# A change to a kernel

A Trainium2 kernel in raw Bass. Each change is traced through the code before it is run; then its result is given, and at the end why.

## The inputs

The reference program's inputs, by name, type and shape:

~~~text
x: float32 [16, 256, 512]
ctx_1024: float32 [16, 256, 512]
g_xattn: float32 [1]
g_ffn: float32 [1]
L0_xattn_Wq: float32 [512, 512]
L0_xattn_Wkv: float32 [512, 1024]
L0_ffn_gate_w: float32 [512, 8]
L0_ffn_gate_b: float32 [8]
L0_ffn_w1: float32 [8, 512, 512]
L0_ffn_b1: float32 [8, 512]
L0_ffn_w2: float32 [8, 512, 512]
L0_ffn_b2: float32 [8, 512]
L0_ffn_w3: float32 [8, 512, 512]
L0_ffn_b3: float32 [8, 512]
~~~

## The kernel

This version passes the check below. Parts that the changes do not touch are left out, as marked.

~~~python
from contextlib import ExitStack
import numpy as np
import concourse.bass as bass
from concourse import mybir
F32 = mybir.dt.float32
F32R = mybir.dt.float32r
I32 = mybir.dt.int32
U32 = mybir.dt.uint32
BF16 = mybir.dt.bfloat16
ALU = mybir.AluOpType
ACT = mybir.ActivationFunctionType
AX_X = mybir.AxisListType.X
P = 128
B, S, D, E = 16, 256, 512, 8
TOK = B * S
# ... lines 16 to 28 stand in the diff
SCALE = 1.0 / float(np.sqrt(D))
def need(eng, sem, value):
    if not isinstance(value, int) or value > 0:
        eng.wait_ge(sem, value)
def exists(m, count):
    return not isinstance(m, int) or 0 <= m < count
def pipeline(eng, body, first, loop_first, loop_end, end):
    assert (loop_end - loop_first) % 2 == 0
    for i in range(first, loop_first):
# ... lines 38 to 44 left out
AHEAD = 4
# ... lines 46 to 52 left out
    for left in range(AHEAD, 0, -1):
        body(tiles - left, left)
def has_tile(ahead, left):
    return ahead < left
def flamingo_block(nc, x, x_t, ctx_t, g_xattn, g_ffn, wq_t, wk_t, wv, gate_w, gate_b,
# ... lines 58 to 61 left out
    slot_pair = nc.dram_tensor("slot_pair", (NSLOT, 2), U32).ap()
    w_dram = [w1, w2, w3]
    b_dram = [b1, b2, b3]
    with ExitStack() as ctx:
        def sem(name):
            return ctx.enter_context(nc.semaphore(name))
        def alloc(stack, name, shape, dt):
            return stack.enter_context(nc.sbuf_tensor(name, shape, dt))
        ident = alloc(ctx, "ident", [P, P], F32)
        tri = alloc(ctx, "tri", [P, P], F32)
        ones = alloc(ctx, "ones", [P, P], F32)
        tg_attn = alloc(ctx, "tg_attn", [P, 1], F32)
        tg_ffn = alloc(ctx, "tg_ffn", [P, 1], F32)
        g_raw = alloc(ctx, "g_raw", [P, 2], F32)
        wq_mean = alloc(ctx, "wq_mean", [P, DC, 2], F32)
# ... lines 77 to 82 stand in the diff
        tokall = alloc(ctx, "tokall", [P, B * RC], U32)
        base = alloc(ctx, "base", [P, RC, E], F32)
        table = alloc(ctx, "table", [P, NT, 2], I32)
        extra = alloc(ctx, "extra", [P, 1], I32)
        tile_onehot = alloc(ctx, "tile_onehot", [P, E, NT], F32)
        part = alloc(ctx, "part", [P, DC], F32)
        v_add = alloc(ctx, "v_add", [P, E, DC], F32)
        v_sum = alloc(ctx, "v_sum", [P, E, DC], F32)
        ind24 = alloc(ctx, "ind24", [3 * E, TOK], BF16)
# ... lines 92 to 101 left out
        with ExitStack() as ph:
# ... lines 103 to 109 left out
            qa_hi = alloc(ph, "qa_hi", [P, DC, S], F32R)
            qa_lo = alloc(ph, "qa_lo", [P, DC, S], F32R)
            v_hi = alloc(ph, "v_hi", [P, RC, D], F32R)
            v_lo = alloc(ph, "v_lo", [P, RC, D], F32R)
            pexp = alloc(ph, "pexp", [P, RC, S], F32)
            pt_hi = alloc(ph, "pt_hi", [P, RC, S], F32R)
            pt_lo = alloc(ph, "pt_lo", [P, RC, S], F32R)
            xt_raw = alloc(ph, "xt_raw", [P, DC, S], F32)
            xt_hi = alloc(ph, "xt_hi", [P, DC, S], F32R)
# ... lines 119 to 124 stand in the diff
            st1 = alloc(ph, "st1", [P, RC, 6], F32)
            mv1 = alloc(ph, "mv1", [P, RC, 2], F32)
            rn1 = alloc(ph, "rn1", [P, 4, RC], F32)
# ... lines 128 to 145 left out
            topf = alloc(ph, "topf", [P, RC, TOPK], F32)
            oh = alloc(ph, "oh", [P, RC, TOPK, E], F32)
            ind3 = alloc(ph, "ind3", [P, RC, 3, E], F32)
            full = alloc(ph, "full", [P, RC, E], F32)
            prod = alloc(ph, "prod", [P, RC, TOPK, E], F32)
            pos = alloc(ph, "pos", [P, RC, TOPK], F32)
# ... lines 152 to 158 stand in the diff
            le = alloc(ph, "le", [P, NT, E - 1], F32)
            lep = alloc(ph, "lep", [P, NT, E - 1], F32)
            tile_e = alloc(ph, "tile_e", [P, NT], F32)
            tile_prev = alloc(ph, "tile_prev", [P, NT], F32)
            row1 = alloc(ph, "row1", [P, NT], F32)
            row2 = alloc(ph, "row2", [P, NT], F32)
            row3 = alloc(ph, "row3", [P, NT], F32)
# ... lines 166 to 174 stand in the diff
            w_lo0 = alloc(ph, "w_lo0", [P, DC, D], F32R)
            w_raw.append(alloc(ph, "w_raw2", [P, DC, D], F32))
            w_hi1 = alloc(ph, "w_hi1", [P, DC, D], F32R)
# ... lines 178 to 195 stand in the diff
            vs_part = alloc(ph, "vs_part", [P, 2, E, DC], BF16)
            vs_rest = alloc(ph, "vs_rest", [P, E, DC], F32)
            v3 = alloc(ph, "v3", [P, DC, 3, E], F32)
            v_rows = alloc(ph, "v_rows", [P, 2, D], F32)
            v24 = alloc(ph, "v24", [3 * E, D], BF16)
        bank = [ctx.enter_context(nc.psum_tensor(f"bank{n}", [P, 512], F32)) for n in range(8)]
        bS = bank[0]
        bQ = [bank[1], bank[2]]
        bV = [bank[3], bank[4]]
# ... lines 205 to 213 stand in the diff
        R_PROB = bR[:, 256:256 + RC * E]
        R_RANK = bR[:, 288:288 + RC * E]
        R_TOT = bR[:, 304:304 + RC * E]
        s_iota = sem("s_iota")
        s_pool_const = sem("s_pool_const")
        s_conv = sem("s_conv")
# ... lines 220 to 235 left out
        xt_his, xt_los = sem("xt_his"), sem("xt_los")
        qa_done, qa_his, qa_los = sem("qa_done"), sem("qa_his"), sem("qa_los")
        sc_done, nbias_ready, exp_done = sem("sc_done"), sem("nbias_ready"), sem("exp_done")
        tp_done, pt_his, pt_los = sem("tp_done"), sem("pt_his"), sem("pt_los")
        v_done, v_his, v_los = sem("v_done"), sem("v_his"), sem("v_los")
        pv_done, coef_ready, x2_done, xn2_out = sem("pv_done"), sem("coef_ready"), sem("x2_done"), sem("xn2_out")
        tg_done, gt_his, gt_los = sem("tg_done"), sem("gt_his"), sem("gt_los")
        gate_done, gmax_ready, gexp_done, probs_ready = sem("gate_done"), sem("gmax_ready"), sem("gexp_done"), sem("probs_ready")
# ... lines 244 to 248 left out
        b_in = [sem(f"b_in{n}") for n in range(3)]
        w_his = [sem(f"w_his{n}") for n in range(3)]
        w_los = [sem(f"w_los{n}") for n in range(3)]
        idx_in, wb_in, gathered = sem("idx_in"), sem("wb_in"), sem("gathered")
        te_done, et_his, et_los = sem("te_done"), sem("et_his"), sem("et_los")
        l_done = [sem(f"l_done{n}") for n in range(3)]
        relu_done = [sem(f"relu_done{n}") for n in range(2)]
        h_his = [sem(f"h_his{n}") for n in range(2)]
        h_los = [sem(f"h_los{n}") for n in range(2)]
        bn_step, gate_step = sem("bn_step"), sem("gate_step")
        tail_small, wsum_step, part_done = sem("tail_small"), sem("wsum_step"), sem("part_done")
# ... lines 260 to 264 left out
        waited = {name: sem(f"waited_{name}") for name in ("sp", "act", "pool", "dve", "pe")}
# ... lines 266 to 276 left out
        def _(sp):
# ... lines 278 to 281 left out
            sp.dma_start(g_raw[:, 0:1], g_xattn.rearrange("(a n) -> a n", a=1).broadcast_to([P, 1])).then_inc(s_small, 16)
            sp.dma_start(g_raw[:, 1:2], g_ffn.rearrange("(a n) -> a n", a=1).broadcast_to([P, 1])).then_inc(s_small, 16)
# ... lines 284 to 291 left out
            def store_xn2(m):
                need(sp, xn2_ready, RC * (m + 1))
                sp.dma_start(xn2_v[bass.ds(m, 1)].rearrange("a p c d -> p a c d"),
                             xn2[:].rearrange("p (a c) d -> p a c d", a=1)).then_inc(xn2_out, 16)
            def batch(b, parity):
                if exists(b + 1, B):
                    need(sp, c_los, b + 1)
                    sp.dma_start(c_raw[:], ctx_t[b + 1] if isinstance(b, int) else
                                 ctx_t[bass.ds(b + 1, 1)].rearrange("a p c s -> (a p) c s")).then_inc(c_in, 16)
# ... lines 301 to 309 left out
                if exists(b + 2, B) and not (isinstance(b, int) and b + 2 == 0):
                    need(sp, xt_los, b + 2)
                    sp.dma_start(xt_raw[:], x_t[b + 2] if isinstance(b, int) else
                                 x_t[bass.ds(b + 2, 1)].rearrange("a p c s -> (a p) c s")).then_inc(xt_in, 16)
# ... lines 314 to 330 left out
            def load_b(n, m):
                if n < 2:
                    need(sp, relu_done[n], DC * m)
                else:
                    need(sp, part_done, m)
                wait_alone(sp, "sp")
                e = sp.value_load(table[0:1, bass.ds(m, 1), 0:1], min_val=0, max_val=E - 1)
                sp.dma_start(bias[n][:], b_dram[n][bass.ds(e, 1)].rearrange("a p c -> (a p) c")
                             ).then_inc(b_in[n], 16)
            def load_idx(m):
# ... lines 341 to 349 stand in the diff
                r = sp.value_load(table[0:1, bass.ds(m, 1), 1:2], min_val=0, max_val=NSLOT - TILE)
                sp.dma_start(wb[:].rearrange("p n a -> p (n a)").bitcast(U32),
                             slot_pair[bass.ds(r, TILE)].rearrange("(o n) a -> o (n a)", o=1).broadcast_to([P, 2 * TILE])
                             ).then_inc(wb_in, 16)
            sp.wait_ge(early_step, NEARLY)
            for n in range(2):
                sp.wait_ge(pair_sent[n], 16 * RC * TOPK * KNOWN // 2)
# ... lines 357 to 393 left out
            for n in range(NSEND):
                sp.wait_ge(pair_sent[n], 16 * RC * TOPK * sends_by_end(n))
# ... lines 396 to 403 left out
        def _(pool):
            pool.memset(zeros[:], 0.0).then_inc(s_zero, 1)
            pool.memset(ident[:], 0.0).then_inc(s_iota, 1)
# ... lines 407 to 415 left out
            pool.iota(iota_i[:], pattern=[[1, E]], base=0, channel_multiplier=0).then_inc(s_iota, 1)
            pool.iota(ebase_i[:], pattern=[[REGION, E]], base=0, channel_multiplier=0).then_inc(s_iota, 1)
            pool.iota(jidx_i[:], pattern=[[1, NT]], base=0, channel_multiplier=0).then_inc(s_iota, 1)
            pool.iota(tokall[:], pattern=[[P, B * RC]], base=0, channel_multiplier=1).then_inc(s_iota, 1)
            pool.wait_ge(s_pool_const, 5)
            def inverse_deviation(mv, rn, done, m):
                wait_alone(pool, "pool")
                pool.tensor_scalar(rn[:, 0, :], mv[:, :, 1], EPS, None, ALU.add).then_inc(done, 1)
# ... lines 424 to 427 left out
            def norm1_scale(m):
# ... lines 429 to 431 left out
                pool.tensor_scalar(rn1[:, 2, :], rn1[:, 1, :], SCALE, None, ALU.mult).then_inc(ln1_small, 1)
                pool.tensor_scalar(rn1[:, 3, :], rn1[:, 1, :], -SCALE, None, ALU.mult).then_inc(ln1_small, 1)
            def norm2_scale(m):
# ... lines 435 to 437 left out
                pool.tensor_scalar(rn2[:, 2, :], mv2[:, :, 0], -1.0, None, ALU.mult).then_inc(ln2_small, 1)
                pool.wait_ge(ln2_small, 4 * m + 3)
                pool.tensor_tensor(rn2[:, 3, :], rn2[:, 2, :], rn2[:, 1, :], ALU.mult).then_inc(ln2_small, 1)
            def context_low(m):
                need(pool, c_his, m + 1)
                pool.tensor_tensor(c_lo[:], c_raw[:], c_hi[:].bitcast(F32), ALU.subtract).then_inc(c_los, 1)
# ... lines 444 to 452 left out
            def batch(b, parity):
# ... lines 454 to 456 left out
                elif exists(b + 1, B):
                    norm1_scale(b + 1)
                    context_low(b + 1)
                if isinstance(b, int) and b == KNOWN + 2:
                    gather(0)
                if exists(b - 2, B):
                    send_pairs(b - 2, parity)
# ... lines 464 to 484 stand in the diff
            send_pairs(B - 3, (B - 3) % 2)
            norm2_scale(B - 1)
            h_low(0, 0)
# ... lines 488 to 504 left out
            pool.wait_ge(xn2_out, 16 * B)
            tile_pipeline(pool, tile, tiles)
            for n in range(3, B * RC, 4):
                pool.wait_ge(res_copied, n // 4 + 1)
                row = x_all[:, n // RC, n % RC]
                pool.tensor_tensor(row, v_rows[:, (n // 4) % 2], row, ALU.add).then_inc(res_pool, 1)
        @block.scalar
        def _(act):
# ... lines 513 to 531 left out
            def pt_high(m):
                need(act, tp_done, m + 1)
                act.activation(pt_hi[:], bS[:].rearrange("p (c s) -> p c s", c=RC), ACT.Copy).then_inc(pt_his, 1)
            def gt_high(m):
# ... lines 536 to 542 stand in the diff
                for k in range(2):
                    need(act, qa_done, 2 * m + k + 1)
                    act.activation(qa_hi[:, 2 * k:2 * k + 2], bQ[k][:].rearrange("p (c s) -> p c s", c=2),
                                   ACT.Copy).then_inc(qa_his, 1)
            def gate_exp(m):
                need(act, gmax_ready, 2 * (m + 1))
                act.activation(gexp[:], logit[:], ACT.Exp, bias=gmax[:, 1:2], accum_out=gsum[:, 0:1]
# ... lines 550 to 577 left out
            for n in range(DC):
                act.wait_ge(s_wq_mean, n + 1)
                act.activation(wq_raw[:, n], wq_raw[:, n], ACT.Identity, bias=wq_mean[:, n, 1:2]).then_inc(s_wq_c, 1)
# ... lines 581 to 592 left out
            act.activation(gw[:, :, 0:E], gw_raw[:], ACT.Copy).then_inc(s_gw_hi, 1)
            pipeline(act, batch, *BATCHES)
            def split_w(n, m):
# ... lines 596 to 614 stand in the diff
            v_high(B - 1)
            pt_high(B - 1)
            gt_high(B - 2)
            et_high(0)
# ... lines 619 to 626 stand in the diff
            split_w(2, 0)
            relu(1, 0)
            gate_exp(B - 1)
            split_w(1, 1)
            relu(0, 1)
            split_w(0, 2)
            et_high(2)
            def tile(j, left):
                if has_tile(0, left):
# ... lines 636 to 645 left out
            for n in range(3, B * RC, 4):
                act.wait_ge(o_done, n + 1)
                need(act, res_pool, n // 4 - 1)
                act.activation(v_rows[:, (n // 4) % 2], bank[n % 8][:], ACT.Copy).then_inc(res_copied, 1)
        @block.vector
        def _(dve):
            dve.wait_ge(s_iota, 6)
            dve.tensor_copy(iota_e[:], iota_i[:]).then_inc(s_conv, 1)
# ... lines 654 to 663 stand in the diff
                    dve.bn_stats(st[:, c], x_all[:, bass.ds(src_batch, 1), c].rearrange("p a d -> p (a d)")
                                 ).then_inc(bn_step, 1)
                dve.wait_ge(bn_step, step_sem_base + RC)
# ... lines 667 to 669 left out
            def low(dst, src, hi, done):
                dve.tensor_tensor(dst, src, hi.bitcast(F32), ALU.subtract).then_inc(done, 1)
            def two(bk):
                return bk[:].rearrange("p (c s) -> p c s", c=2)
            def exp_bias(m):
# ... lines 675 to 679 left out
                dve.tensor_tensor(nbias[:], smax[:], rn1[:, 3, :], ALU.mult).then_inc(nbias_ready, 1)
# ... lines 681 to 684 left out
            def xt_low(m):
                need(dve, xt_his, m + 1)
                low(xt_lo[:], xt_raw[:], xt_hi[:], xt_los)
            def v_pt_low(m):
                for k in range(RC):
                    need(dve, v_his, 2 * m + k + 1)
                    low(v_lo[:, k], bV[k][:], v_hi[:, k], v_los)
                need(dve, pt_his, m + 1)
                low(pt_lo[:], two(bS), pt_hi[:], pt_los)
# ... lines 694 to 700 stand in the diff
                dve.tensor_copy(ind24[:, bass.ds(m * S, S)], R_IND).then_inc(slot_step, 1)
                dve.tensor_tensor(base[:, 1], base[:, 0], R_TOT[:, 0:E], ALU.add).then_inc(slot_step, 1)
                dve.wait_ge(slot_step, NSTEP * m + 2)
                dve.tensor_tensor(full[:].rearrange("p c e -> p (c e)"), R_RANK,
                                  base[:].rearrange("p c e -> p (c e)"), ALU.add).then_inc(slot_step, 1)
                dve.wait_ge(slot_step, NSTEP * m + 3)
                dve.tensor_tensor(base[:, 0], base[:, 1], R_TOT[:, E:2 * E], ALU.add).then_inc(slot_step, 1)
                dve.tensor_tensor(prod[:], oh[:], full[:].unsqueeze(2).broadcast_to([P, RC, TOPK, E]), ALU.mult
                                  ).then_inc(slot_step, 1)
                dve.wait_ge(slot_step, NSTEP * m + 5)
                dve.tensor_reduce(pos[:], prod[:], AX_X, ALU.add).then_inc(slot_step, 1)
# ... lines 712 to 718 left out
                dve.tensor_copy(both[:, :, :, 1].bitcast(F32), top[:, :, 0:TOPK]).then_inc(slot_step, 1)
# ... lines 720 to 723 left out
            def gate_softmax(m):
                need(dve, gate_done, m + 1)
                dve.tensor_scalar(logit_low[:], R_LOGIT_LOW, gb[:, 0:1], None, ALU.add).then_inc(gate_step, 1)
                dve.wait_ge(gate_step, 3 * m + 1)
                dve.tensor_tensor(logit[:], R_LOGIT, logit_low[:], ALU.add).then_inc(gate_step, 1)
                dve.wait_ge(gate_step, 3 * m + 2)
                dve.tensor_reduce(gmax[:, 0:1], logit[:], AX_X, ALU.max).then_inc(gmax_ready, 1)
                dve.wait_ge(gmax_ready, 2 * m + 1)
                dve.tensor_scalar(gmax[:, 1:2], gmax[:, 0:1], -1.0, None, ALU.mult).then_inc(gmax_ready, 1)
# ... lines 733 to 735 left out
                dve.tensor_scalar(probs[:], gexp[:], gsum[:, 1:2], None, ALU.mult).then_inc(probs_ready, 1)
            def attended(m):
# ... lines 738 to 740 left out
                dve.tensor_scalar(coef[:], rsum[:], tg_attn[:, 0:1], None, ALU.mult).then_inc(coef_ready, 1)
                dve.wait_ge(coef_ready, 2 * m + 2)
                for c in range(RC):
                    row = x_all[:, bass.ds(m, 1), c].rearrange("p a d -> p (a d)")
                    need(dve, pv_done, 2 * m + c + 1)
                    dve.scalar_tensor_tensor(out=row, in0=bV[c][:], scalar=coef[:, c:c + 1], in1=row,
                                             op0=ALU.mult, op1=ALU.add).then_inc(x2_done, 1)
                dve.wait_ge(x2_done, 2 * m + 2)
                need(dve, ln2_small, 4 * m)
                stats(m, st2, mv2, ln2_stat, bn_before(m, False))
            def two_best(m):
# ... lines 752 to 762 left out
                dve.tensor_copy(topf[:], topi[:, :, 0:TOPK]).then_inc(top_step, 1)
# ... lines 764 to 769 left out
                for r in range(3):
                    dve.tensor_tensor(ind3[:, :, r], oh[:, :, 0], oh[:, :, 1], ALU.add).then_inc(top_step, 1)
# ... lines 772 to 798 left out
            def tile_list(do, first, n, passed):
                do(dve.tensor_tensor_scan(cum[:], onesE[:], ntile[:], 0.0, ALU.mult, ALU.add))
                do(dve.tensor_tensor(le[:, 0:n], cum[:, 0:E - 1].unsqueeze(1).broadcast_to([P, n, E - 1]),
                                     jidx[:, 0:n].unsqueeze(2).broadcast_to([P, n, E - 1]), ALU.is_le))
                do(dve.tensor_reduce(tile_e[:, first:first + n], le[:, 0:n], AX_X, ALU.add))
                do(dve.tensor_tensor(lep[:, 0:n], le[:, 0:n],
# ... lines 805 to 810 stand in the diff
                do(dve.scalar_tensor_tensor(out=row3[:, 0:n], in0=tile_e[:, rows], scalar=float(REGION),
                                            in1=row2[:, 0:n], op0=ALU.mult, op1=ALU.add))
                do(dve.tensor_copy(table[:, rows, 0], tile_e[:, rows]))
                do(dve.tensor_copy(table[:, rows, 1], row3[:, 0:n]))
                do(dve.tensor_tensor(tile_onehot[:, :, rows], tile_e[:, rows].unsqueeze(1).broadcast_to([P, E, n]),
                                     iota_e[:].unsqueeze(2).broadcast_to([P, E, n]), ALU.is_equal))
            def early_table():
# ... lines 818 to 827 stand in the diff
                step = [0]
# ... lines 829 to 838 stand in the diff
                do(dve.tensor_scalar(row1[:, 0:NT - EARLY], row1[:, 0:NT - EARLY], before[:, 0:1], None, ALU.add))
                do(dve.tensor_scalar(extra[:], cum[:, E - 1:E], float(NT_MIN - EARLY), None, ALU.subtract))
                write_table(do, EARLY, NT - EARLY)
            def bn_before(m, first_norm):
                if first_norm:
                    seconds = m - 1 if not isinstance(m, int) else max(0, m - 1)
                    return RC * (m + seconds)
                firsts = m + 2 if not isinstance(m, int) else min(B, m + 2)
                return RC * (m + firsts)
            def wq_minus_mean(n):
                dve.wait_ge(s_wq_in[n], 16)
                dve.tensor_reduce(wq_mean[:, n, 0:1], wq_raw[:, n], AX_X, ALU.add).then_inc(s_wq_sum, 1)
                dve.wait_ge(s_wq_sum, n + 1)
                dve.tensor_scalar(wq_mean[:, n, 1:2], wq_mean[:, n, 0:1], -1.0 / D, None, ALU.mult).then_inc(s_wq_mean, 1)
# ... lines 853 to 863 left out
            for n in range(DC):
                dve.wait_ge(a_his, n + 1)
                low(a_lo[:, n], bA[n][:], a_hi[:, n], a_los)
            dve.wait_ge(s_wv_hi, 1)
            low(wv_lo[:], wv_raw[:], wv_hi[:], s_wv_lo)
            dve.wait_ge(s_gw_hi, 1)
            low(gw[:, :, GLO:GLO + E], gw_raw[:], gw[:, :, 0:E], s_gw_lo)
            dve.wait_ge(s_tanh, 2)
            pipeline(dve, batch, *BATCHES)
            def w_low(n, m):
                dve.wait_ge(w_his[n], m + 1)
# ... lines 875 to 888 stand in the diff
                dve.tensor_reduce(wsum[:], wb[:, :, 1], AX_X, ALU.add).then_inc(wsum_step, 1)
                dve.wait_ge(wsum_step, 2 * m + 2)
# ... lines 891 to 900 stand in the diff
                need(dve, v_acc, 2 * m)
                dve.scalar_tensor_tensor(out=part[:], in0=bias[2][:], scalar=wsum[:, 0:1], in1=acc[:],
                                         op0=ALU.mult, op1=ALU.add).then_inc(part_done, 1)
                dve.wait_ge(part_done, m + 1)
                dve.tensor_tensor(v_add[:], part[:].unsqueeze(1).broadcast_to([P, E, DC]),
                                  tile_onehot[:, :, bass.ds(m, 1)].broadcast_to([P, E, DC]), ALU.mult
                                  ).then_inc(v_acc, 1)
                dve.wait_ge(v_acc, 2 * m + 1)
                dve.tensor_tensor(v_sum[:], v_sum[:], v_add[:], ALU.add).then_inc(v_acc, 1)
# ... lines 910 to 943 left out
            def tile(j, left):
                if has_tile(0, left):
                    w_low(2, j)
                    h_high(1, j)
                if has_tile(1, left):
                    w_low(1, j + 1)
                    h_high(0, j + 1)
                if has_tile(2, left):
# ... lines 952 to 958 stand in the diff
            def vlink(ins):
                vstep[0] += 1
                ins.then_inc(v_step, 1)
                dve.wait_ge(v_step, vstep[0])
            dve.wait_ge(v_acc, 2 * tiles)
            vlink(dve.tensor_scalar(vs[:], v_sum[:], tg_ffn[:, 0:1], None, ALU.mult))
            vlink(dve.tensor_copy(vs_part[:, 0], vs[:]))
            vlink(dve.tensor_tensor(vs_rest[:], vs[:], vs_part[:, 0], ALU.subtract))
# ... lines 967 to 974 left out
            dve.tensor_copy(v24[:], bank[0][0:3 * E, :]).then_inc(v24_ready, 1)
            for n in range(B * RC):
                if n % 4 != 3:
                    dve.wait_ge(o_done, n + 1)
                    row = x_all[:, n // RC, n % RC]
                    dve.tensor_tensor(row, bank[n % 8][:], row, ALU.add).then_inc(res_dve, 1)
        @block.tensor
        def _(pe):
            def split_product(out_ap, left, right, done=None):
                n = len(left[0])
                for i in range(n):
                    lh, ll, rh, rl = left[0][i], left[1][i], right[0][i], right[1][i]
                    pe.matmul(out_ap, lh, rh, start=(i == 0), stop=False)
                    pe.matmul(out_ap, lh, rl, start=False, stop=False)
                    last = pe.matmul(out_ap, ll, rh, start=False, stop=(i == n - 1))
                if done is not None:
                    last.then_inc(done, 1)
# ... lines 992 to 994 left out
            def transpose_rows(src, banks, done):
                for dc in range(DC):
                    for c in range(RC):
                        last = pe.transpose(banks[dc // 2][:, (dc % 2) * S + c * P:(dc % 2) * S + (c + 1) * P],
                                            src[:, c, dc * P:(dc + 1) * P], ident[:])
                    if dc % 2 == 1:
                        last.then_inc(done, 1)
            for c in range(DC):
                pe.wait_ge(s_wq_lo, c + 1)
                pe.wait_ge(s_wk_lo, c + 1)
                for n in range(DC):
                    rows = slice(n * P, (n + 1) * P)
                    pe.matmul(bA[n][:], wq_hi[:, c, rows], wk_hi[:, c], start=(c == 0), stop=False)
                    pe.matmul(bA[n][:], wq_hi[:, c, rows], wk_lo[:, c], start=False, stop=False)
                    last = pe.matmul(bA[n][:], wq_lo[:, c, rows], wk_hi[:, c], start=False, stop=(c == DC - 1))
                    if c == DC - 1:
                        last.then_inc(a_mm, 1)
# ... lines 1012 to 1026 left out
            def ranks(m):
# ... lines 1028 to 1031 left out
                for c in range(RC):
                    last = pe.transpose(bR[0:3 * E, c * P:(c + 1) * P],
                                        ind3[:, c].rearrange("p r e -> p (r e)"), ident[:])
                last.then_inc(rank_done, 1)
            def pt_transposes(m):
                need(pe, exp_done, RC * (m + 1))
                for k in range(RC):
                    for c in range(RC):
                        last = pe.transpose(bS[:, k * S + c * P:k * S + (c + 1) * P],
                                            pexp[:, c, k * P:(k + 1) * P], ident[:])
                last.then_inc(tp_done, 1)
# ... lines 1043 to 1049 stand in the diff
                for n in range(DC):
                    split_product(bQ[n // 2][:, (n % 2) * S:(n % 2 + 1) * S], cols(a_hi, a_lo, n * P, P),
                                  cols(xt_hi, xt_lo, 0, S), qa_done if n % 2 == 1 else None)
            def gate_logits(m):
                if isinstance(m, int) and m == 0:
                    pe.wait_ge(s_gw_lo, 1)
                need(pe, gt_los, 2 * (m + 1))
# ... lines 1057 to 1060 left out
                for i in range(1, DC):
                    last = pe.matmul(bR[0:GLO + E, 0:S], gw[:, i], gt_hi[:, i], start=False, stop=(i == DC - 1))
                last.then_inc(gate_done, 1)
# ... lines 1064 to 1068 left out
            def gate_transposes(m):
                need(pe, probs_ready, m + 1)
                wait_alone(pe, "pe")
                for c in range(RC):
                    last = pe.transpose(R_PROB[:, c * E:(c + 1) * E], probs[:, c * P:(c + 1) * P],
                                        ident[0:E, 0:E])
                last.then_inc(pt8_done, 1)
            def batch(b, parity):
# ... lines 1077 to 1091 left out
                if isinstance(b, int) and b == BATCHES[0]:
                    values(0, 0)
                if exists(b - 1, B):
                    gate_logits(b - 1)
                if exists(b, B):
                    p_times_v(b)
            pipeline(pe, batch, *BATCHES)
# ... lines 1099 to 1127 stand in the diff
            def layer3_by_parts(m):
                need(pe, w_los[2], m + 1)
                need(pe, part_done, m)
                for i in range(DC):
# ... lines 1132 to 1148 stand in the diff
            ranks(B - 3)
            values(B - 1, 1)
# ... lines 1151 to 1158 stand in the diff
            layer1_half(0, 1)
            row_transposes(1)
            xn2_transposes(B - 1)
            ranks(B - 2)
            layer2_half(0, 0)
            gate_logits(B - 1)
            layer2_half(0, 1)
# ... lines 1166 to 1168 left out
            row_transposes(2)
            layer3_half(0, 0)
            ranks(B - 1)
            layer3_half(0, 1)
            def tile(j, left):
                if has_tile(0, left):
                    layer2_half(j, 0)
                    layer2_half(j, 1)
                if has_tile(1, left):
                    layer1_half(j + 1, 0)
                    layer1_half(j + 1, 1)
                if has_tile(2, left):
                    row_transposes(j + 2)
                if left == 1:
# ... lines 1183 to 1186 left out
            tile(1, AHEAD + 1)
            tile_pipeline(pe, tile, tiles_in_use(pe))
            pe.wait_ge(v_step, 1 + 7)
            for c in range(DC):
                last = pe.transpose(bank[0][0:3 * E, c * P:(c + 1) * P],
                                    v3[:, c].rearrange("p r e -> p (r e)"), ident[:])
            last.then_inc(vt_done, 1)
# ... lines 1194 to 1237 left out
~~~

## The check

Each version is built for the chip and then run in the instruction-level simulator with its race detector on. The run must end, and the outputs must be finite and agree with the reference within bounds. A version can fail by a data race, a semaphore race, a deadlock, NaN or inf, wrong values, a read of memory that it has not written, or a refusal by the build. The simulator fills memory that was never written with NaN and refuses most reads of bytes that still belong to an earlier tile. The race detector takes semaphore waits and drains, with what follows from them, as order. Queue order serves between TensorE's matmuls and transposes, except in the row-tile case below; on another engine it does not order a compute instruction's write after an earlier compute instruction's read, whatever the distance. It also counts as data races, when nothing orders them, two engines on one PSUM bank and 32-partition quadrant, reads included; two matmuls from different row tiles of one tiling mode into one bank and quadrant; and two Pool instructions in which different Q7 cores both read or both write the same 16 partitions, the cores being counted from each operand's start partition. A wait on an engine's compute instruction covers its earlier compute instructions. Most reads of SBUF or PSUM bytes last written under another tensor's name are refused, padding included.

## Change 1, to the kernel above

~~~diff
--- before.py
+++ after.py
@@ -16,13 +16,14 @@
 TOPK = 2
 DC = D // P
 RC = S // P
-TILE = 256
-TH = TILE // P
-EXPERTS_OWN = (DC * D + 6 * DC * TILE) * 4 + 224
-NT_MIN = TOK * TOPK // TILE
-NT = NT_MIN + E - 1
-TILE_SHIFT = TILE.bit_length() - 1
-REGION = TOK
+TILE = 352
+CHUNKS = [(a, min(P, TILE - a)) for a in range(0, TILE, P)]
+TH = len(CHUNKS)
+EXPERTS_OWN = (TH * D + DC * D + 3 * DC * TILE) * 4 + 224
+TILES_MAX = -(-TOK // TILE)
+NT_MIN = -(-TOK * TOPK // TILE)
+NT = (TOK * TOPK + E * (TILE - 1)) // TILE
+REGION = TILES_MAX * TILE
 NSLOT = E * REGION
 GLO = 32
 EPS = 1e-5
@@ -77,6 +78,7 @@
         iota_i = alloc(ctx, "iota_i", [P, E], I32)
         ebase_i = alloc(ctx, "ebase_i", [P, E], I32)
         jidx_i = alloc(ctx, "jidx_i", [P, NT], I32)
+        thr = alloc(ctx, "thr", [P, TILES_MAX], F32)
         iota_e = alloc(ctx, "iota_e", [P, E], F32)
         ebase = alloc(ctx, "ebase", [P, E], F32)
         jidx = alloc(ctx, "jidx", [P, NT], F32)
@@ -119,6 +121,9 @@
             xt_lo = alloc(ph, "xt_lo", [P, DC, S], F32R)
             zeros = alloc(ph, "zeros", [P, NSLOT // P], F32)
             alloc(ph, "experts_own_room", [P, EXPERTS_OWN // 4 - NSLOT // P], F32)
+            gt_hi = alloc(ph, "gt_hi", [P, DC, S], F32R)
+            gt_lo = alloc(ph, "gt_lo", [P, DC, S], F32R)
+            xn2 = alloc(ph, "xn2", [P, RC, D], F32)
             gw_raw = alloc(ph, "gw_raw", [P, DC, E], F32)
             gw = alloc(ph, "gw", [P, DC, GLO + E], F32R)
             gb = alloc(ph, "gb", [E, 1], F32)
@@ -152,7 +157,7 @@
             slot_u = alloc(ph, "slot_u", [P, NSEND, RC * TOPK], U32)
             pair = alloc(ph, "pair", [P, NSEND, RC * TOPK, 2], U32)
             cnt = alloc(ph, "cnt", [P, E], F32)
-            cnt_i = alloc(ph, "cnt_i", [P, 2, E], I32)
+            cnt_low = alloc(ph, "cnt_low", [P, E], F32)
             ntile = alloc(ph, "ntile", [P, E], F32)
             cum = alloc(ph, "cum", [P, E], F32)
             onesE = alloc(ph, "onesE", [P, E], F32)
@@ -166,9 +171,6 @@
             before = alloc(ph, "before", [P, E], F32)
             ntile_all = alloc(ph, "ntile_all", [P, E], F32)
             passed = alloc(ph, "passed", [P, E - 1], F32)
-            xn2 = alloc(ph, "xn2", [P, RC, D], F32)
-            gt_hi = alloc(ph, "gt_hi", [P, DC, S], F32R)
-            gt_lo = alloc(ph, "gt_lo", [P, DC, S], F32R)
         with ExitStack() as ph:
             w_raw = [alloc(ph, f"w_raw{n}", [P, DC, D], F32) for n in range(2)]
             w_hi0 = alloc(ph, "w_hi0", [P, DC, D], F32R)
@@ -178,18 +180,22 @@
             w_hi2 = alloc(ph, "w_hi2", [P, DC, D], F32R)
             w_lo2 = alloc(ph, "w_lo2", [P, DC, D], F32R)
             wb = alloc(ph, "wb", [P, TILE, 2], F32)
-            xg = alloc(ph, "xg", [P, TH, D], F32)
             et_hi = alloc(ph, "et_hi", [P, DC, TILE], F32R)
             et_lo = alloc(ph, "et_lo", [P, DC, TILE], F32R)
+            alloc(ph, "xt_rest", [P, (3 * DC * S + RC * S - 2 * TILE - 2 * DC * TILE)], F32)
+            xg = alloc(ph, "xg", [P, TH, D], F32)
             w_lo1 = alloc(ph, "w_lo1", [P, DC, D], F32R)
-            h = [alloc(ph, f"h{n}", [P, DC, TILE], F32) for n in range(2)]
-            h_hi = [alloc(ph, f"h_hi{n}", [P, DC, TILE], F32R) for n in range(2)]
-            h_lo = [alloc(ph, f"h_lo{n}", [P, DC, TILE], F32R) for n in range(2)]
+            h = alloc(ph, "h", [P, DC, TILE], F32)
+            h_hi0 = alloc(ph, "h_hi0", [P, DC, TILE], F32R)
+            h_lo0 = alloc(ph, "h_lo0", [P, DC, TILE], F32R)
             bias = [alloc(ph, f"bias{n}", [P, DC], F32) for n in range(3)]
             idx = alloc(ph, "idx", [P, TH, 2], U32)
             nb3 = alloc(ph, "nb3", [P, DC], F32)
             wsum = alloc(ph, "wsum", [P, 1], F32)
             acc = alloc(ph, "acc", [P, DC], F32)
+            h_hi1 = alloc(ph, "h_hi1", [P, DC, TILE], F32R)
+            h_lo1 = alloc(ph, "h_lo1", [P, DC, TILE], F32R)
+            h_hi, h_lo = [h_hi0, h_hi1], [h_lo0, h_lo1]
             w_hi, w_lo = [w_hi0, w_hi1, w_hi2], [w_lo0, w_lo1, w_lo2]
         with ExitStack() as ph:
             vs = alloc(ph, "vs", [P, E, DC], F32)
@@ -205,9 +211,15 @@
         bG = [bank[5], bank[6]]
         bR = bank[7]
         bA = [bank[3], bank[4], bank[5], bank[6]]
-        bL = [[bank[0], bank[3]], [bank[4], bank[5]], [bank[6], bank[7]]]
-        bZ = [bank[6], bank[7], bank[0], bank[3]]
-        bT = [bank[1], bank[2]]
+        def layer_banks(n, m):
+            first = {(0, 0): (0, 1, 2, 3), (0, 1): (4, 5, 6, 2), (1, 0): (2, 3, 0, 1)}
+            own = (0, 1, 2, 3) if n == 1 else (4, 5, 6, 7)
+            return [bank[b] for b in (first.get((n, m), own) if isinstance(m, int) else own)]
+        def row_banks(m):
+            first = {0: (1, 2, 0), 1: (4, 5, 6), 2: (3, 0, 1)}
+            return [bank[b] for b in (first.get(m, (0, 1, 2)) if isinstance(m, int) else (0, 1, 2))]
+        def gate_banks(m):
+            return [bank[0], bank[1]] if isinstance(m, int) and m == B - 1 else bG
         R_LOGIT = bR[0:E, 0:S]
         R_LOGIT_LOW = bR[GLO:GLO + E, 0:S]
         R_IND = bR[0:3 * E, 0:S]
@@ -341,9 +353,8 @@
                 need(sp, gathered, 16 * TH * m)
                 wait_alone(sp, "sp")
                 r = sp.value_load(table[0:1, bass.ds(m, 1), 1:2], min_val=0, max_val=NSLOT - TILE)
-                sp.dma_start(idx[:].rearrange("p h a -> p (h a)"),
-                             slot_pair[bass.ds(r, TILE)].rearrange("(p h) a -> p (h a)", p=P)
-                             ).then_inc(idx_in, 16)
+                for c, (first, rows) in enumerate(CHUNKS):
+                    sp.dma_start(idx[0:rows, c], slot_pair[bass.ds(r + first, rows)]).then_inc(idx_in, 16)
             def load_wb(m):
                 need(sp, part_done, m)
                 wait_alone(sp, "sp")
@@ -464,21 +475,23 @@
                 if exists(b, B):
                     norm2_scale(b)
             def gather(m):
-                need(pool, idx_in, 16 * (m + 1))
+                need(pool, idx_in, 16 * TH * (m + 1))
                 if isinstance(m, int) and m == 0:
                     pool.wait_ge(xn2_ready, RC * KNOWN + 1)
-                    pool.wait_ge(xt_los, B)
-                need(pool, te_done, 2 * m)
+                need(pool, te_done, TH * m)
                 wait_alone(pool, "pool")
                 rows = xn2_dram[0:KNOWN * S] if isinstance(m, int) and m < EARLY else xn2_dram
-                for t in range(TH):
-                    pool.indirect_dma_start(xg[:, t], None, rows,
-                                            bass.IndirectOffsetOnAxis(ap=idx[:, t, 0:1], axis=0)
+                for c, (_, n) in enumerate(CHUNKS):
+                    pool.indirect_dma_start(xg[0:n, c], None, rows,
+                                            bass.IndirectOffsetOnAxis(ap=idx[0:n, c, 0:1], axis=0)
                                             ).then_inc(gathered, 16)
             def h_low(n, m):
+                if n == 1 and isinstance(m, int) and m == 0:
+                    pool.wait_ge(gate_done, B)
+                    pool.wait_ge(xn2_out, 16 * B)
                 for k in range(2):
                     pool.wait_ge(h_his[n], 2 * m + k + 1)
-                    pool.tensor_tensor(h_lo[n][:, 2 * k:2 * k + 2], h[n][:, 2 * k:2 * k + 2],
+                    pool.tensor_tensor(h_lo[n][:, 2 * k:2 * k + 2], h[:, 2 * k:2 * k + 2],
                                        h_hi[n][:, 2 * k:2 * k + 2].bitcast(F32), ALU.subtract).then_inc(h_los[n], 1)
             pipeline(pool, batch, *BATCHES)
             gather(1)
@@ -536,7 +549,7 @@
                 need(act, gate_done, m)
                 for k in range(2):
                     need(act, tg_done, 2 * m + k + 1)
-                    act.activation(gt_hi[:, 2 * k:2 * k + 2], bG[k][:].rearrange("p (c s) -> p c s", c=2),
+                    act.activation(gt_hi[:, 2 * k:2 * k + 2], gate_banks(m)[k][:].rearrange("p (c s) -> p c s", c=2),
                                    ACT.Copy).then_inc(gt_his, 1)
             def qa_high(m):
                 need(act, sc_done, m)
@@ -596,19 +609,24 @@
                 act.wait_ge(w_in[n], 16 * (m + 1))
                 need(act, l_done[n], 2 * m)
                 act.activation(w_hi[n][:], w_raw[n][:], ACT.Copy).then_inc(w_his[n], 1)
+            def relu_half(n, m, k):
+                act.wait_ge(l_done[n], 2 * m + k + 1)
+                if n == 0:
+                    need(act, h_los[1], 2 * (m - 1) + k + 1)
+                else:
+                    need(act, h_los[0], 2 * m + k + 1)
+                for oc in range(2 * k, 2 * k + 2):
+                    act.activation(h[:, oc], layer_banks(n, m)[oc][:, 0:TILE], ACT.Relu,
+                                   bias=bias[n][:, oc:oc + 1]).then_inc(relu_done[n], 1)
             def relu(n, m):
                 act.wait_ge(b_in[n], 16 * (m + 1))
-                for oc in range(DC):
-                    if oc % 2 == 0:
-                        act.wait_ge(l_done[n], 2 * m + oc // 2 + 1)
-                        need(act, h_los[n], 2 * (m - 1) + oc // 2 + 1)
-                    act.activation(h[n][:, oc], bL[n][oc // 2][:, (oc % 2) * TILE:(oc % 2 + 1) * TILE], ACT.Relu,
-                                   bias=bias[n][:, oc:oc + 1]).then_inc(relu_done[n], 1)
+                relu_half(n, m, 0)
+                relu_half(n, m, 1)
             def et_high(m):
                 need(act, l_done[0], 2 * m)
-                for k in range(2):
-                    act.wait_ge(te_done, 2 * m + k + 1)
-                    act.activation(et_hi[:, 2 * k:2 * k + 2], bT[k][:].rearrange("p (c s) -> p c s", c=2),
+                for c, (a, n) in enumerate(CHUNKS):
+                    act.wait_ge(te_done, TH * m + c + 1)
+                    act.activation(et_hi[:, :, a:a + n], row_banks(m)[c][:, 0:DC * n].rearrange("p (c s) -> p c s", c=DC),
                                    ACT.Copy).then_inc(et_his, 1)
             exp(B - 1)
             norm2(B - 2)
@@ -619,8 +637,10 @@
             split_w(0, 0)
             gate_exp(B - 2)
             split_w(1, 0)
-            relu(0, 0)
+            act.wait_ge(b_in[0], 16)
+            relu_half(0, 0, 0)
             norm2(B - 1)
+            relu_half(0, 0, 1)
             et_high(1)
             gt_high(B - 1)
             split_w(0, 1)
@@ -654,10 +674,11 @@
             dve.tensor_copy(ebase[:], ebase_i[:]).then_inc(s_conv, 1)
             dve.tensor_copy(jidx[:], jidx_i[:]).then_inc(s_conv, 1)
             dve.tensor_copy(base[:, 0], ebase_i[:]).then_inc(s_conv, 1)
+            dve.tensor_scalar(thr[:], jidx_i[:, 0:TILES_MAX], float(TILE), None, ALU.mult).then_inc(s_conv, 1)
             dve.memset(gw[:].bitcast(F32), 0.0).then_inc(s_gw_zero, 1)
             dve.memset(v_sum[:], 0.0).then_inc(v_step, 1)
             dve.wait_ge(v_step, 1)
-            dve.wait_ge(s_conv, 4)
+            dve.wait_ge(s_conv, 5)
             def stats(src_batch, st, mv, done, step_sem_base):
                 wait_alone(dve, "dve")
                 for c in range(RC):
@@ -694,7 +715,7 @@
             def gt_low(m):
                 for k in range(2):
                     need(dve, gt_his, 2 * m + k + 1)
-                    low(gt_lo[:, 2 * k:2 * k + 2], two(bG[k]), gt_hi[:, 2 * k:2 * k + 2], gt_los)
+                    low(gt_lo[:, 2 * k:2 * k + 2], two(gate_banks(m)[k]), gt_hi[:, 2 * k:2 * k + 2], gt_los)
             def slots(m, parity):
                 k = buf(m, parity)
                 dve.wait_ge(rank_done, m + 1)
@@ -805,6 +826,13 @@
                                      passed.unsqueeze(1).broadcast_to([P, n, E - 1]), ALU.mult))
                 do(dve.tensor_reduce(tile_prev[:, 0:n], lep[:, 0:n], AX_X, ALU.add))
                 do(dve.tensor_tensor(row1[:, 0:n], jidx[:, 0:n], tile_prev[:, 0:n], ALU.subtract))
+            def count_tiles(do, out, less):
+                passed_k = le[:].rearrange("p n e -> p (n e)")[:, 0:E * TILES_MAX].rearrange("p (e k) -> p e k", e=E)
+                do(dve.tensor_tensor(cnt[:], base[:, 0], ebase[:], ALU.subtract))
+                do(dve.tensor_scalar(cnt_low[:], cnt[:], float(less), None, ALU.subtract))
+                do(dve.tensor_tensor(passed_k, thr[:].unsqueeze(1).broadcast_to([P, E, TILES_MAX]),
+                                     cnt_low[:].unsqueeze(2).broadcast_to([P, E, TILES_MAX]), ALU.is_le))
+                do(dve.tensor_reduce(out, passed_k, AX_X, ALU.add))
             def write_table(do, first, n):
                 rows = slice(first, first + n)
                 do(dve.tensor_scalar(row2[:, 0:n], row1[:, 0:n], float(TILE), None, ALU.mult))
@@ -818,10 +846,7 @@
                 step = [0]
                 def do(ins):
                     link(ins, early_step, step)
-                do(dve.tensor_tensor(cnt[:], base[:, 0], ebase[:], ALU.subtract))
-                do(dve.tensor_copy(cnt_i[:, 0], cnt[:]))
-                do(dve.tensor_scalar(cnt_i[:, 1], cnt_i[:, 0], TILE_SHIFT, None, ALU.arith_shift_right))
-                do(dve.tensor_copy(ntile[:], cnt_i[:, 1]))
+                count_tiles(do, ntile[:], TILE)
                 tile_list(do, 0, EARLY, ntile[:, 0:E - 1])
                 write_table(do, 0, EARLY)
             def full_table():
@@ -829,10 +854,7 @@
                 def do(ins):
                     link(ins, table_step, step)
                 do(dve.tensor_reduce(before[:], tile_onehot[:, :, 0:EARLY], AX_X, ALU.add))
-                do(dve.tensor_tensor(cnt[:], base[:, 0], ebase[:], ALU.subtract))
-                do(dve.tensor_scalar(cnt_i[:, 0], cnt[:], float(TILE - 1), None, ALU.add))
-                do(dve.tensor_scalar(cnt_i[:, 1], cnt_i[:, 0], TILE_SHIFT, None, ALU.arith_shift_right))
-                do(dve.tensor_copy(ntile_all[:], cnt_i[:, 1]))
+                count_tiles(do, ntile_all[:], 1)
                 do(dve.tensor_tensor(ntile[:], ntile_all[:], before[:], ALU.subtract))
                 do(dve.tensor_tensor(passed[:], ntile_all[:, 0:E - 1], before[:, 1:E], ALU.subtract))
                 tile_list(do, EARLY, NT - EARLY, passed[:])
@@ -875,14 +897,17 @@
                 low(w_lo[n][:], w_raw[n][:], w_hi[n][:], w_los[n])
             def h_high(n, m):
                 need(dve, l_done[n + 1], 2 * m)
+                if n == 1 and isinstance(m, int) and m == 0:
+                    dve.wait_ge(gate_done, B)
                 for k in range(2):
                     dve.wait_ge(relu_done[n], DC * m + 2 * k + 2)
-                    dve.tensor_copy(h_hi[n][:, 2 * k:2 * k + 2], h[n][:, 2 * k:2 * k + 2]).then_inc(h_his[n], 1)
+                    dve.tensor_copy(h_hi[n][:, 2 * k:2 * k + 2], h[:, 2 * k:2 * k + 2]).then_inc(h_his[n], 1)
             def et_low(m):
-                for k in range(2):
-                    dve.wait_ge(et_his, 2 * m + k + 1)
-                    low(et_lo[:, 2 * k:2 * k + 2], two(bT[k]), et_hi[:, 2 * k:2 * k + 2], et_los)
-            def weighted_sum(m, left=AHEAD):
+                for c, (a, n) in enumerate(CHUNKS):
+                    dve.wait_ge(et_his, TH * m + c + 1)
+                    low(et_lo[:, :, a:a + n], row_banks(m)[c][:, 0:DC * n].rearrange("p (c s) -> p c s", c=DC),
+                        et_hi[:, :, a:a + n], et_los)
+            def weighted_sum(m):
                 dve.wait_ge(b_in[2], 16 * (m + 1))
                 dve.wait_ge(wb_in, 16 * (m + 1))
                 dve.tensor_scalar(nb3[:], bias[2][:], -1.0, None, ALU.mult).then_inc(wsum_step, 1)
@@ -891,10 +916,8 @@
                 for oc in range(DC):
                     if oc % 2 == 0:
                         dve.wait_ge(l_done[2], 2 * m + oc // 2 + 1)
-                    z = bZ[oc][:, 0:TILE] if left == 1 else bL[2][oc // 2][:, (oc % 2) * TILE:(oc % 2 + 1) * TILE]
-                    dve.scalar_tensor_tensor(out=z.rearrange("p (h t) -> p h t", h=TH),
-                                             in0=z.rearrange("p (h t) -> p h t", h=TH), scalar=nb3[:, oc:oc + 1],
-                                             in1=wb[:, :, 1].rearrange("p (t h) -> p h t", h=TH),
+                    z = layer_banks(2, m)[oc][:, 0:TILE]
+                    dve.scalar_tensor_tensor(out=z, in0=z, scalar=nb3[:, oc:oc + 1], in1=wb[:, :, 1],
                                              op0=ALU.max, op1=ALU.mult,
                                              accum_out=acc[:, oc:oc + 1]).then_inc(tail_small, 1)
                     dve.wait_ge(tail_small, DC * m + oc + 1)
@@ -952,7 +975,7 @@
                     w_low(0, j + 2)
                     et_low(j + 2)
                 if has_tile(0, left):
-                    weighted_sum(j, left)
+                    weighted_sum(j)
             tiles = tiles_in_use(dve)
             tile_pipeline(dve, tile, tiles)
             vstep = [1]
@@ -1043,7 +1066,9 @@
             def xn2_transposes(m):
                 need(pe, xn2_ready, RC * (m + 1))
                 need(pe, gt_los, 2 * m)
-                transpose_rows(xn2, bG, tg_done)
+                if isinstance(m, int) and m == B - 1:
+                    need(pe, relu_done[0], 2)
+                transpose_rows(xn2, gate_banks(m), tg_done)
             def x_times_a(m):
                 need(pe, xt_los, m + 1)
                 need(pe, qa_los, 2 * m)
@@ -1099,29 +1124,37 @@
             def layer_half(n, m, k):
                 src_hi, src_lo = (et_hi, et_lo) if n == 0 else (h_hi[n - 1], h_lo[n - 1])
                 for oc in range(2 * k, 2 * k + 2):
-                    split_product(bL[n][k][:, (oc % 2) * TILE:(oc % 2 + 1) * TILE],
+                    split_product(layer_banks(n, m)[oc][:, 0:TILE],
                                   cols(w_hi[n], w_lo[n], oc * P, P), cols(src_hi, src_lo, 0, TILE),
                                   l_done[n] if oc % 2 == 1 else None)
             def layer1_half(m, k):
                 need(pe, w_los[0], m + 1)
-                need(pe, et_los, 2 * (m + 1))
-                need(pe, relu_done[0], DC * m)
-                if isinstance(m, int) and m == 0 and k == 1:
-                    need(pe, x2_done, RC * B - 1)
+                need(pe, et_los, TH * (m + 1))
+                if isinstance(m, int) and m == 0:
+                    if k == 1:
+                        need(pe, x2_done, RC * B - 1)
+                elif isinstance(m, int) and m == 1:
+                    if k == 1:
+                        need(pe, relu_done[1], 1)
+                else:
+                    need(pe, part_done, m - 1)
                 layer_half(0, m, k)
             def layer2_half(m, k):
+                need(pe, w_los[1], m + 1)
+                need(pe, h_los[0], 2 * (m + 1))
                 if isinstance(m, int) and m == 0:
-                    need(pe, x2_done, RC * B)
                     if k == 1:
                         need(pe, gt_los, 2 * B)
-                need(pe, w_los[1], m + 1)
-                need(pe, h_los[0], 2 * (m + 1))
-                need(pe, relu_done[1], DC * m)
+                else:
+                    need(pe, et_los, TH * (m + 2) if not isinstance(m, int) or m < NT_MIN else 0)
+                    need(pe, relu_done[1], DC * m)
+                if isinstance(m, int) and m == 1:
+                    need(pe, relu_done[0], 2 * DC)
                 layer_half(1, m, k)
             def layer3_half(m, k):
                 need(pe, w_los[2], m + 1)
                 need(pe, h_los[1], 2 * (m + 1))
-                need(pe, part_done, m)
+                need(pe, relu_done[0], DC * (m + 1) + (3 if k == 0 and isinstance(m, int) and m == 0 else 2 + 2 * k))
                 if isinstance(m, int) and m == 0 and k == 1:
                     need(pe, slot_step, NSTEP * (B - 1) + 4)
                 layer_half(2, m, k)
@@ -1132,17 +1165,30 @@
                     if i % 2 == 0:
                         need(pe, h_los[1], 2 * m + i // 2 + 1)
                     for oc in range(DC):
-                        z = bZ[oc][:, 0:TILE]
+                        z = layer_banks(2, m)[oc][:, 0:TILE]
                         rows = slice(oc * P, (oc + 1) * P)
                         pe.matmul(z, w_hi[2][:, i, rows], h_hi[1][:, i], start=(i == 0), stop=False)
                         pe.matmul(z, w_hi[2][:, i, rows], h_lo[1][:, i], start=False, stop=False)
                         last = pe.matmul(z, w_lo[2][:, i, rows], h_hi[1][:, i], start=False, stop=(i == DC - 1))
                         if i == DC - 1 and oc % 2 == 1:
                             last.then_inc(l_done[2], 1)
-            def row_transposes(m):
+            def row_transposes(m, chunks=range(TH)):
                 need(pe, gathered, 16 * TH * (m + 1))
-                need(pe, et_los, 2 * m)
-                transpose_rows(xg, bT, te_done)
+                for c in chunks:
+                    n = CHUNKS[c][1]
+                    if isinstance(m, int) and m == 0:
+                        need(pe, pt_los, B if c == 2 else 0)
+                    elif isinstance(m, int) and m == 1:
+                        need(pe, x2_done, RC * B)
+                        need(pe, gt_los, 2 * (B - 1))
+                    elif isinstance(m, int) and m == 2:
+                        need(pe, relu_done[1], 2 + c)
+                    else:
+                        need(pe, relu_done[1], DC * (m - 2) + c + 1)
+                    for dc in range(DC):
+                        last = pe.transpose(row_banks(m)[c][:, dc * n:(dc + 1) * n], xg[0:n, c, dc * P:(dc + 1) * P],
+                                            ident[0:n, 0:n])
+                    last.then_inc(te_done, 1)
             scores(B - 1)
             gate_transposes(B - 3)
             values(B - 1, 0)
@@ -1151,8 +1197,9 @@
             pt_transposes(B - 1)
             xn2_transposes(B - 2)
             need(pe, qa_los, 2 * B)
-            row_transposes(0)
+            row_transposes(0, range(2))
             gate_logits(B - 2)
+            row_transposes(0, range(2, TH))
             p_times_v(B - 1)
             layer1_half(0, 0)
             gate_transposes(B - 2)
~~~

### Trace

1. Hunks in order.
 - Constants: TILE 256→352, CHUNKS, TH=3, EXPERTS_OWN, TILES_MAX, NT_MIN, NT, REGION.
 - SBUF: `thr` is new. `gt_hi`, `gt_lo` and `xn2` move behind `experts_own_room`, and `cnt_low` replaces `cnt_i`.
 - Expert phase: `xg` moves, `xt_rest` is new, `h` becomes one buffer, `h_hi1`/`h_lo1` come last.
 - PSUM: `layer_banks`, `row_banks`, `gate_banks`.
 - SP: three idx loads per tile.
 - Pool: gather by chunk, new waits in `h_low`.
 - ACT: `gt_high`, `relu_half`, `et_high`, prologue order.
 - DVE: `thr`, `gt_low`, `count_tiles`, `h_high`, `et_low`, `weighted_sum`.
 - PE: `xn2_transposes`, waits of layers 1 to 3, banks of the by-parts layer, `row_transposes`, prologue.

2. Constants. CHUNKS = (0,128), (128,128), (256,96). TILES_MAX = 12, NT_MIN = 24, NT = 11000 // 352 = 31, REGION = 4224, NSLOT = 33792, and NSLOT/P = 264 exactly. EXPERTS_OWN = 7808·4+224 = 31456 bytes against 32992 before. `thr` adds 48 bytes, while the NT-sized tensors shrink from 39 to 31 entries. Space shrinks.

3. Overlay. `wb` 704, `et_hi` 1408, `et_lo` 1408 and `xt_rest` 64 words sum to 3584, which equals `pt_lo` 512 plus 3·1024 for the xt buffers. After that `xg` lies on `zeros` and the room. The own part is 1536+2048+3·1408 = 7808 words plus seven small tensors at 32 bytes = 224. So `h_hi1`/`h_lo1` (2816 words) lie inside `gt_hi`, `gt_lo`, `xn2` (3072 words). Could they overwrite live data? `h_high(1, 0)` waits `gate_done, B`, after PE has read the gt buffers, and `h_low(1, 0)` adds `xn2_out, 16 * B`. Closed.

4. Was the removed `pool.wait_ge(xt_los, B)` still needed? `xg` no longer touches `xt_raw`. The new writer there is `et_high(0)`, which waits `te_done`. PE increments that after `x_times_a(B-1)`, which waited `xt_los, B`. Closed. `wb` now covers the first 192 words of `xt_raw`; the wait before `load_wb(0)` is in left-out lines. Any wait that frees `pt_lo` after the last PV product also follows `xt_los` B.

5. Index path. Slot r+a+row goes to `idx[row, c]`, to `xg[row, c]`, to column a+row of `et`, and `wb[:, :, 1]` has the same slot order. Only rows 0:96 of chunk 2 are written, gathered and transposed, with `ident[0:n, 0:n]`. Three DMAs give 48 per tile, and gather waits `16 * TH * (m + 1)`, the full total. The next load waits `gathered, 16 * TH * m`, so no partial count can satisfy it. Closed.

6. Counts. Early: `thr ≤ cnt-352` counts floor(cnt/352). Full: `thr ≤ cnt-1` counts ceil. `passed_k` takes 96 of 31·7 = 217 words. Four `do` calls replace four in each table, so NEARLY stays consistent. `thr` is covered by `s_conv` 5. Legal DVE operands.

7. Prologue banks. Chunks 0 and 1 of tile 0 use banks 1, 2 after `qa_los, 2 * B`; chunk 2 uses bank 0 after `pt_los, B`. Layer 1 of tile 0 uses 0,1,2,3: half 0 follows `et_los` 3, and bank 3 follows `x2_done` 2B-1. `xn2_transposes(B-1)` takes banks 0, 1 after `relu_done[0]` 2, and ACT runs `relu_half(0,0,0)` before `norm2(B-1)`, so there is no cycle. Rows of tile 1 use 4,5,6 after `x2_done` 2B and `gt_los` 2(B-1). Layer 2 of tile 0 uses 2,3 after `h_los[0]` 2, then 0,1 after `gt_los` 2B. Rows of tile 2 use 3,0,1 at `relu_done[1]` 2,3,4, matching oc 1,2,3. Layer 1 of tile 1 reuses bank 2 only after `relu_done[1]` 1. No conflict found.

8. Tile 1 and a middle tile j. Layer 2 (0-3) waits for `relu_done[1]` DC·j and for the row banks' readers. Layer 1 of j+1 (4-7) waits `part_done` j, which frees layer 3 of j-1. Rows of j+2 wait `relu_done[1], DC * (m - 2) + c + 1` with m=j+2, so oc c of layer 2 of j has been read. Layer 3 waits `relu_done[0]` at 4(j+1)+2+2k, the two banks just read. Width 352·4 = 1408 bytes fits the 2048-byte bank that the Trainium skill's PSUM page gives one matmul.

9. Single `h`. `relu(1,m)` waits `h_los[0]` 2m+k+1, and `relu(0,m)` waits `h_los[1]` 2(m-1)+k+1. `h_los` follows `h_his`, so both the DVE and the Pool readers are done. Closed.

10. The wait on row-bank readers: `need(pe, et_los, TH * (m + 2) if not isinstance(m, int) or m < NT_MIN else 0)`. For m=1 it wants 9, i.e. `et_low` of tiles 0,1,2; `row_transposes(2)` stands before `tile(1, AHEAD + 1)`. In general it wants `et_low(m+1)` finished. Does tile m+1 always exist?

11. Run the epilogue `for left in range(AHEAD, 0, -1): body(tiles - left, left)`, with T = tiles.
 - left=4: j=T-4, layer 2 wants 3(T-2); rows T-2 are then made.
 - left=3: j=T-3, wants 3(T-1); `has_tile(2, 3)` holds, rows T-1 are made.
 - left=2: j=T-2, wants 3T, and `has_tile(2, 2)` is false. DVE's last `et_low` was T-1, so `et_los` ends at 3T. Satisfied.
 - left=1: j=T-1, `has_tile(0, 1)` holds, so `layer2_half(T-1, 0)` runs and wants `et_los` ≥ 3(T+1).
 For T=24 this is 75 against 72.

12. Can a further increment arrive? `et_los` comes from `et_low`, three per tile. DVE's tile body calls it under `has_tile(2, left)` as `et_low(j + 2)`, matching PE's `row_transposes(j + 2)`. Tile T gets neither rows nor an `et_low`. The DVE prologue calls are left out, but they must be tiles 0 to 3, since each call's own waits go with its tile number.

13. Could the `else 0` branch save it? It needs an int m ≥ 24. `tiles_in_use(pe)` has its body left out, but `extra` is computed on the chip from `cum` minus NT_MIN-EARLY, and each engine asks for its own count. So T is a runtime value and `tiles - left` is not an int. The first half of the condition selects the wait, and `need` always emits it for a non-int. Nothing depends on `left`, which `layer2_half` does not receive.

14. Consequence: PE stops before layer 2 of the last tile. `l_done[1]` never reaches its value, `relu(1, T-1)` and `weighted_sum(T-1)` never run, and DVE stays at `v_acc, 2 * tiles`. Every schedule reaches this.

15. Weighing. The prologue and steady-state accesses traced have their orders, and no earlier race or illegal operand appears in printed lines. The certain fault is the last tile's wait for the row transposes of a tile that does not exist. The forecast is a run that hangs near its end.

Verdict before the run: it deadlocks (chance of passing: 5 in 100).

### Result

The version deadlocked.

~~~text
DeadlockException: Deadlock detected!
simulate(): machine quiescent with 17 timeline(s) still parked — deadlock:
  core 0 I-1570: parked on SemWait { wait: SyncWait { sync_type: semaphore, id: 215, ant_name: Some("res_dve"), wait_mode: sem_ge_imm, wait_value: Some(2), wait_reg: None }, receive_overhead_ns: 0 }
  core 0 I-2191: parked on SemWait { wait: SyncWait { sync_type: semaphore, id: 202, ant_name: Some("h_his1"), wait_mode: sem_ge_reg, wait_value: None, wait_reg: Some("Pool_tmp_2182") }, receive_overhead_ns: 35 }
  core 0 I-2924: parked on SemWait { wait: SyncWait { sync_type: semaphore, id: 197, ant_name: Some("l_done1"), wait_mode: sem_ge_reg, wait_value: None, wait_reg: Some("Activation_tmp_2907") }, receive_overhead_ns: 4 }
  core 0 I-4455: parked on SemWait { wait: SyncWait { sync_type: semaphore, id: 200, ant_name: Some("relu_done1"), wait_mode: sem_ge_reg, wait_value: None, wait_reg: Some("DVE_tmp_4410") }, receive_overhead_ns: 7 }
[cut]
~~~

## Trying a fix

Steps 11 and 14 found it. Activation is parked on `l_done1`, DVE on `relu_done1`, Pool on `h_his1`: the chain behind layer 2 of the last tile. I-1570's `res_dve` wait for 2 comes later still. PE's own line is not among those shown before the cut.

~~~diff
--- before.py
+++ after.py
@@ -1140,5 +1140,5 @@
                     need(pe, part_done, m - 1)
                 layer_half(0, m, k)
-            def layer2_half(m, k):
+            def layer2_half(m, k, left=AHEAD):
                 need(pe, w_los[1], m + 1)
                 need(pe, h_los[0], 2 * (m + 1))
@@ -1147,5 +1147,5 @@
                         need(pe, gt_los, 2 * B)
                 else:
-                    need(pe, et_los, TH * (m + 2) if not isinstance(m, int) or m < NT_MIN else 0)
+                    need(pe, et_los, TH * (m + 2) if has_tile(1, left) else 0)
                     need(pe, relu_done[1], DC * m)
                 if isinstance(m, int) and m == 1:
@@ -1220,6 +1220,6 @@
             def tile(j, left):
                 if has_tile(0, left):
-                    layer2_half(j, 0)
-                    layer2_half(j, 1)
+                    layer2_half(j, 0, left)
+                    layer2_half(j, 1, left)
                 if has_tile(1, left):
                     layer1_half(j + 1, 0)
~~~

With `left` equal to 1 no wait for tile T is emitted; all other tiles keep theirs. Banks 0 to 3 stay ordered: `layer1_half(T-1)` already waited `et_los` 3T, and `relu_done[1]` covers layer 2 of T-2. `layer3_by_parts` finds banks 4 to 7 read, since it waits `part_done` T-1. No space or count changes. The remaining risk is a fault in the tail, which has not run yet, or in left-out lines; a pass is the likelier end. Chance of passing: 77 in 100.

The patched version passed the check.

The run confirms that the wait of `layer2_half` was the fault and that no second one lay behind it in the simulator; the patched version was not run on a chip. It is a cure: where `has_tile(1, left)` is false there is no next tile, and the rows of T-1 keep their order through the `et_los` 3T of `layer1_half(T-1)`. Nothing is given up, and no other printed wait needs mending. "`layer3_by_parts` finds banks 4 to 7 read" assumes its call in left-out lines.

## Why change 1 failed

The rule comes from the code: a wait may not ask for more increments than its producers make. Here the producer `et_low` runs under `has_tile(2, left)` and the waiter under `has_tile(0, left)`, so the waiter outlives it in the tail.

Before the change no such wait was needed: the row banks `bT` were banks 1 and 2, apart from the layer banks `bL`. The Trainium skill's page on debugging hangs lists unsatisfiable semaphore waits as a cause of hangs, so a chip would hang too (not run).

The trace in hindsight. Steps 10 to 13 decided it, and the recount agrees. Step 14 is false in "DVE stays at `v_acc, 2 * tiles`": DVE stops earlier, in `h_high(1, T-1)`, on `relu_done[1]`, as I-4455 shows. The rest of that chain holds. Steps 12 and 13 leaned on left-out lines (DVE's prologue calls, the body of `tiles_in_use`); the register-valued waits in the message fit a run-time T. The patched version keeps the overlays, bank tables and single `h`, so its pass supports the closures of steps 3 to 9 in the simulator only.

To carry over. When a pipelined loop gains a wait on work for a later tile, run the epilogue's last trips and compare each awaited value with the producers' final total, since that tile may not exist there.
